# A change to a kernel

A Trainium2 kernel in raw Bass for eight cores. Each change is traced through the code before it is run; then its result is given, and at the end why.

## The inputs

From the reference program:

~~~python
kernel_name = 'mk_macaron_d1_jaxref_1024_a3c2a1'
def setup_inputs(seed: int = 0):
    np.random.seed(seed)
    _w = jnp.asarray
    def _L0_attn_setup():
        import jax, jax.numpy as jnp
        import numpy as np
        import math
        N_HEADS, D_HEAD, D_MODEL = (16, 64, 1024)
        B, S = (4, 2048)
        NEG_MASK = -100000.0
        key = jax.random.key(seed)
        ks = jax.random.split(key, 9)
        bound = math.sqrt(6.0 / (D_MODEL + D_HEAD))
        def w(k):
            return jax.random.uniform(k, (N_HEADS, D_MODEL, D_HEAD), jnp.float32, -bound, bound)
        return {'x': jax.random.normal(ks[0], (B, S, D_MODEL), jnp.float32), 'Q_w': w(ks[1]), 'Q_b': jnp.zeros((N_HEADS, D_HEAD), jnp.float32), 'K_w': w(ks[2]), 'K_b': jnp.zeros((N_HEADS, D_HEAD), jnp.float32), 'V_w': w(ks[3]), 'V_b': jnp.zeros((N_HEADS, D_HEAD), jnp.float32), 'O_w': jax.random.uniform(ks[4], (N_HEADS, D_HEAD, D_MODEL), jnp.float32, -bound, bound), 'O_b': jnp.zeros((D_MODEL,), jnp.float32)}
    _L0_attn_in = _L0_attn_setup()
    def _L0_ffn_setup():
        import jax, jax.numpy as jnp
        import numpy as np
        D_MODEL, D_FF, RANK = (1024, 4096, 256)
        B, S = (4, 4096)
        key = jax.random.key(seed)
        ks = jax.random.split(key, 7)
        return {'x': jax.random.normal(ks[0], (B, S, D_MODEL), dtype=jnp.float32), 'U1': jax.random.normal(ks[1], (D_MODEL, RANK), dtype=jnp.float32) * 0.02, 'V1': jax.random.normal(ks[2], (RANK, D_FF), dtype=jnp.float32) * 0.02, 'b1': jnp.zeros((D_FF,), dtype=jnp.float32), 'U2': jax.random.normal(ks[3], (D_FF, RANK), dtype=jnp.float32) * 0.02, 'V2': jax.random.normal(ks[4], (RANK, D_MODEL), dtype=jnp.float32) * 0.02, 'b2': jnp.zeros((D_MODEL,), dtype=jnp.float32)}
    _L0_ffn_in = _L0_ffn_setup()
    _d = {
        "L0_attn_x": _L0_attn_in["x"],
        "L0_attn_Q_w": _L0_attn_in["Q_w"],
        "L0_attn_Q_b": _L0_attn_in["Q_b"],
        "L0_attn_K_w": _L0_attn_in["K_w"],
        "L0_attn_K_b": _L0_attn_in["K_b"],
        "L0_attn_V_w": _L0_attn_in["V_w"],
        "L0_attn_V_b": _L0_attn_in["V_b"],
        "L0_attn_O_w": _L0_attn_in["O_w"],
        "L0_attn_O_b": _L0_attn_in["O_b"],
        "L0_ffn_U1": _L0_ffn_in["U1"],
        "L0_ffn_V1": _L0_ffn_in["V1"],
        "L0_ffn_b1": _L0_ffn_in["b1"],
        "L0_ffn_U2": _L0_ffn_in["U2"],
        "L0_ffn_V2": _L0_ffn_in["V2"],
        "L0_ffn_b2": _L0_ffn_in["b2"],
    }
    _x0 = _d["L0_attn_x"]
    _d["L0_attn_x"] = jax.random.normal(jax.random.fold_in(jax.random.key(seed), 1), (8, 2048, 1024), dtype=_x0.dtype)
    del _x0
    return _d
~~~

## The kernel

This version passes the check below. Parts that the changes do not touch are left out, as marked.

~~~python
import numpy as np
import ml_dtypes
import concourse.bass as bass
import concourse.mybir as mybir
from concourse.bass_utils import run_bass_kernel_spmd
F32 = mybir.dt.float32
BF16 = mybir.dt.bfloat16
AF = mybir.ActivationFunctionType
OP = mybir.AluOpType
AX = mybir.AxisListType
S = 2048
D = 1024
NM = D // 128
NP = 8
RK = 256
DF = 4096
NF = DF // 128
TC = 512
NCH = S // TC
EPS = 1e-5
KB = 1024
LAG = 3
C_B1, C_B2, C_QB, C_KB, C_OB, NCOL = 0, 32, 40, 48, 56, 64
class Signal:
    def __init__(self, name, step=1):
        self.name, self.step = name, step
        self.sem, self.n, self.value = None, 0, {}
    def begin(self, nc):
        self.sem, self.n = (nc.alloc_semaphore(self.name) if nc else None), 0
    def mark(self, key):
        self.n += self.step
        self.value[key] = self.n
        return self.sem, self.step
    def at(self, key):
        return self.sem, self.value.get(key, 0)
class Counting:
    def same(self, *args, **kw):
        return self
# ... lines 39 to 41 left out
    def __init__(self, e):
        self.e, self.seen = e, {}
    def wait_ge(self, sem, value):
        if value > self.seen.get(id(sem), 0):
            self.seen[id(sem)] = value
            self.e.wait_ge(sem, value)
def build_nc():
    nc = bass.Bass("TRN2", target_bir_lowering=False, dynamic_dma_scratch_size=2048)
    def dram(name, shape, dt=F32, kind="ExternalInput"):
        return nc.dram_tensor(name, shape, dt, kind=kind).ap()
# ... lines 52 to 70 left out
    def region(size):
        o = pos[0]
        pos[0] += size
        assert pos[0] <= 229344, pos[0]
        return o
    def at(name, shape, dt, off):
        return nc.alloc_sbuf_tensor_at(name, [128] + shape, dt, offset=off)
    R_X, R_YB, R_AT = region(64 * KB), region(32 * KB), region(32 * KB)
    R_V, R_QK, R_PT, R_W = region(24 * KB), region(24 * KB), region(8 * KB), region(16 * KB)
    R_SQ, R_RS, R_VAR = region(8 * KB), region(4 * KB), region(4 * KB)
    R_C = region(5 * KB)
# ... lines 82 to 89 left out
    cols = at("cols", [NCOL], F32, R_C + 2 * KB)
# ... lines 91 to 97 left out
    nmax = small[:, 9:17]
    ucol = small[:, 17:21]
    nbias = small[:, 21:25]
    ps = nc.alloc_psum_tensor("ps", [128, 8, 512], F32)
    u1b = at("u1b", [NM, RK], BF16, R_PT)
    v2b = at("v2b", [2, D], BF16, R_PT + 4 * KB)
    v1b = at("v1b", [8, 2, 512], BF16, R_AT)
    u2b = at("u2b", [NF, RK], BF16, R_AT + 16 * KB)
    NST = 6
    stg = at("stg", [NST, 1024], F32, R_V)
    hb = at("hb", [4, TC], BF16, R_QK)
    pb = at("pb", [2, 2, TC], BF16, R_QK + 4 * KB)
    qm = at("qm", [2, 2, TC], BF16, R_QK + 8 * KB)
    sq1 = at("sq1", [NM, TC], BF16, R_W + 8 * KB)
    V = [at(f"V{i}", [16, 2, 192], BF16, R_V + 12 * KB * i) for i in range(2)]
    QZ = [at(f"QZ{i}", [2, S], BF16, R_QK + 12 * KB * i) for i in range(2)]
    KM = [at(f"KM{i}", [S], BF16, R_QK + 12 * KB * i + 8 * KB) for i in range(2)]
    pt = at("pt", [4, 2, TC], BF16, R_PT)
    wqk = at("wqk", [2, NM, 128], BF16, R_W)
    wvb = at("wvb", [NM, 256], BF16, R_W + 4 * KB)
    wst = at("wst", [2, NM, 128], F32, R_W + 8 * KB)
    nsq_a = at("nsq_a", [4, TC], BF16, R_SQ)
    nsq_b = at("nsq_b", [4, TC], BF16, R_PT)
    LR = [at("LR0", [TC], F32, R_RS + 2 * KB), at("LR1", [TC], F32, R_VAR + 2 * KB)]
    wo = at("wo", [NM, NP, 128], BF16, R_W)
    wos = at("wos", [3, NP, 128], F32, R_V)
    xb3 = [at("xb3a", [NM, TC], BF16, R_QK + 12 * KB), at("xb3b", [NM, TC], BF16, R_V)]
    u1c = at("u1c", [NM, RK], BF16, R_QK + 20 * KB)
    pb2 = at("pb2", [2, 2, TC], BF16, R_V + 8 * KB)
    v1c = at("v1c", [8, 2, 512], BF16, R_YB)
    u2c = at("u2c", [NF, RK], BF16, R_YB + 16 * KB)
    v2c = at("v2c", [2, D], BF16, R_V + 12 * KB)
    qm2 = at("qm2", [2, 2, TC], BF16, R_V + 16 * KB)
    hb2 = at("hb2", [4, TC], BF16, R_PT)
    def flat(ap):
        return ap.rearrange("p a b -> p (a b)")
    def tiles(n, c):
        return (yb[:, c] if n < 3 else xb3[c % 2][:, :, :]), (sq1 if n == 1 and c else sq)
    plan = []
    def do(name, *args):
        plan.append((name,) + args)
    bank_n = [0]
    def main_bank():
        bank_n[0] += 1
        return 6 + bank_n[0] % 2
    def side_bank():
        return 6 + (bank_n[0] + 1) % 2
    def qk_units(p, which, ch, q="dve"):
        b = main_bank()
        for k in range(NM):
            do("qk", p, which, ch, k, b, q)
            yield
    def v_units(gr, kt0):
        b = main_bank()
        for u in range(8):
            do("v", gr, kt0, u, b)
            yield
    def o_units(c, m, b=None):
        b = main_bank() if b is None else b
        for k in range(NP):
            do("o", c, m, k, b)
            yield
    def norm_units(p, which, ch):
        do("norm", p, which, ch, side_bank())
        yield
    def bound_units(p):
        do("bound_out", p, side_bank())
        yield
    def center_units(pieces):
        do("center", tuple(pieces), side_bank())
        yield
        yield
    def qk_pieces(p):
        return [("q", p), ("k", p)]
    def v_pieces(gr):
        return [("v", gr, 0), ("v", gr, 1)]
    def mid(p, main, which):
        for u, _ in enumerate(main, 1):
            yield
            if u == 4:
                for w, ch in which:
                    yield from norm_units(p, w, ch)
    def go(units):
        for _ in units:
            pass
    extra = {}
    def put(c, s, name, *args):
        extra.setdefault(NF * c + s, []).append((name,) + args)
    def ffn_steps(n):
        g_end = NCH * NF
        for g in range(g_end + 2):
            if g < g_end:
                do("v1", n, g)
            for name, *args in extra.pop(g, []):
                if name == "go":
                    go(args[0]())
                else:
                    do(name, *args)
            if g >= 2:
                u = g - 2
                if u % NF == 1:
                    do("u2", n, u - 1)
                if u % NF:
                    do("u2", n, u)
        assert not extra
# ... lines 203 to 220 left out
        for m in range(8):
            put(c, 3 + (3 * m) // 2, "tile", 1, c - 1, m, (7, 5, 6)[m % 3])
            if m % 2:
                put(c, 3 + (3 * m) // 2, "prep", 2, c - 1, m // 2)
        put(c, 17, "stat", 2, c - 1, 7, 5)
        if c + 1 < NCH:
            for i in range(4):
                put(c, 14 + i, "prep", 1, c + 1, i)
            put(c, 20, "stat", 1, c + 1, 6, 7)
        put(c, 23, "break1", c, 5, 6)
        for m in range(8):
            put(c, 26 + (3 * m) // 4, "scale", c - 1, m)
    put(1, 9, "keep")
    put(1, 20, "v_ones", 0)
    put(2, 18, "v_ones", 1)
    put(2, 20, "q_zeros", 1)
    put(3, 1, "load_qk", 0, 0)
    put(3, 1, "load_qk", 0, 1)
    put(3, 1, "load_vb", 0)
    put(3, 1, "load_cf")
    for w in range(2):
        put(3, 6 + w, "cast_qk", 0, w)
    put(3, 14, "go", lambda: center_units(qk_pieces(0)))
    for j in range(2):
        put(3, 14, "load_v", 0, j)
        put(3, 20, "cast_v", 0, j)
    put(3, 22, "go", lambda: center_units(v_pieces(0)))
    for kt in (0, 2):
        put(3, 23, "go", lambda kt=kt: v_units(0, kt))
    for w in range(2):
        put(3, 24, "load_qk", 1, w)
    ffn_steps(1)
    do("q_zeros", 0)
    go(qk_units(0, 0, 0))
    for m in range(NM):
        do("tile", 1, 3, m, (5, 3, 4, 0, 1, 2)[m % 6])
        if m % 2:
            do("prep", 2, 3, m // 2)
    for kt in (4, 6, 8):
        go(v_units(0, kt))
    do("stat", 2, 3, 5, 3)
    do("root2")
    go(qk_units(0, 1, 0, "act"))
    go(mid(0, qk_units(0, 0, 1), [(0, 0)]))
    for m in range(NM):
        do("scale", 3, m)
    go(mid(0, qk_units(0, 1, 1, "act"), [(1, 0)]))
    go(mid(0, qk_units(0, 0, 2), [(0, 1)]))
# ... lines 269 to 276 left out
    ORDER = [(0, 0), (1, 0), (0, 1), (1, 1), (2, 0), (2, 1), (3, 0), (3, 1)]
# ... lines 278 to 283 left out
    NS = len(steps)
    pair_end = {p: max(i for i in range(NS) if steps[i][0] == p) for p in range(NP)}
# ... lines 286 to 293 left out
        def last_norm():
            yield from norms[7]
            do("bound", p + 1)
        side = dict(zip((1, 2, 4, 5, 6, 7, 8) if gr < 4 else (1, 2, 3, 4, 5, 6, 7), norms))
        after = {}
# ... lines 299 to 371 left out
    def pull(upto):
        nonlocal acc
        while acc < upto:
            if next(win, "end") == "end":
                return
            acc += 1
# ... lines 378 to 430 left out
    signals = []
    def signal(name, step=1):
        signals.append(Signal(name, step))
        return signals[-1]
# ... lines 435 to 439 left out
    kept = {n: signal("kept_" + n, 16) for n in ("v1", "u2", "u1", "v2")}
    again = {n: signal("again_" + n, 16) for n in ("v1", "u2", "u1", "v2")}
    stored = signal("stored", 16)
    u1_colsum, mean_mm, square_mm, u1_mm, v1_mm, u2_mm, v2_mm = (signal(n) for n in (
        "u1_colsum", "mean_mm", "square_mm", "u1_mm", "v1_mm", "u2_mm", "v2_mm"))
    center_mm, qk_mm, v_mm, norm_mm, bound_mm, s_mm, av_mm, o_mm = (signal(n) for n in (
        "center_mm", "qk_mm", "v_mm", "norm_mm", "bound_mm", "s_mm", "av_mm", "o_mm"))
    sq_act, mean_sq, root_ln, root, gelu, qm_act, k_act = (signal(n) for n in (
        "sq_act", "mean_sq", "root_ln", "root", "gelu", "qm_act", "k_act"))
    bound_ln, bound_root, exped, den_ln, den_inv = (signal(n) for n in (
        "bound_ln", "bound_root", "exped", "den_ln", "den_inv"))
    u1_cast, u1_ready, v1_cast, v2_cast, b2_half = (signal(n) for n in (
        "u1_cast", "u1_ready", "v1_cast", "v2_cast", "b2_half"))
    xb_dve, sq_dve, var_dve, pb_dve, qm_dve, x_add, y_dve = (signal(n) for n in (
        "xb_dve", "sq_dve", "var_dve", "pb_dve", "qm_dve", "x_add", "y_dve"))
    centered, qk_dve, nsq_dve, nmax_dve, bound_dve, nbias_dve, v_dve, attn_dve, wo_dve, x_attn = (
        signal(n) for n in ("centered", "qk_dve", "nsq_dve", "nmax_dve", "bound_dve", "nbias_dve",
                            "v_dve", "attn_dve", "wo_dve", "x_attn"))
    eps_set, u2_cast, xb_pool, sq_pool, w_cast, ones_set, zeros_set, masked, y_pool = (signal(n) for n in (
        "eps_set", "u2_cast", "xb_pool", "sq_pool", "w_cast", "ones_set", "zeros_set", "masked", "y_pool"))
    def xb_made(n, c, i):
        return (xb_pool if n == 2 and c == NCH - 1 else xb_dve).at((n, c, i))
    def sq_made(n, c, i):
        if (n, c) == (1, 0) or (n, c) == (2, NCH - 1):
            return sq_act.at((n, c, i))
        return (sq_dve if n == 1 else sq_pool).at((n, c, i))
    def y_made(c, m):
        return (y_pool if c == NCH - 1 and m % 2 else y_dve).at((c, m))
    def root_made(n, c):
        if n == 1:
            return root.at((1, c - 1) if c else (1, -1))
        if n == 2:
            return root.at((1, c + 1))
        return root.at((3, c))
    def qk_made(p, which, ch):
        return (k_act if which == 1 and p == 0 else qk_dve).at((p, which, ch))
    def pt_made(i):
        return (masked if steps[i][3] >= steps[i][4] - 2 else exped).at(i)
    def sq_before(n, c):
        if n == 1:
            return (1, c - 1) if c > 1 else None
        if n == 2:
            return (2, c - 1) if c else (1, 0)
        return (3, c - 1) if c else None
    STG = [("u1", 0), ("u1", 1)] + [(k, j) for j in range(8) for k in ("v1", "u2")] + [("v2", 0), ("v2", 1)]
    SLOT = {key: n % NST for n, key in enumerate(STG)}
    STG_CAST = {"u1": u1_ready, "v1": v1_cast, "u2": u2_cast, "v2": v2_cast}
    PIECE = {("q", p): (0, wqk[:, 0]) for p in range(NP)} | {("k", p): (1, wqk[:, 1]) for p in range(NP)} | {
        ("v", gr, j): (j, wvb[:, :, 128 * j:128 * (j + 1)]) for gr in range(4) for j in range(2)}
    FFN = {1: (u1b, v1b, u2b, v2b, hb, pb, qm), 3: (u1c, v1c, u2c, v2c, hb2, pb2, qm2)}
    def tensor(e):
        w = Waiter(e)
        freed = {}
        def bank(b):
            if b in freed:
                sig, key = freed[b]
                w.wait_ge(*sig.at(key))
        def sums(n, c, b, src, sig):
            for k in range(NM):
                if sig is mean_mm:
                    w.wait_ge(*xb_made(n, c, k // 2))
                else:
                    w.wait_ge(*sq_made(n, c, k // 2))
                i = e.matmul(ps[:, b, :], ones, src[:, k, :], start=(k == 0), stop=(k == NM - 1))
            i.then_inc(*sig.mark((n, c)))
        def u1_half(n, c, m, b):
            bank(b)
            if n == 1:
                w.wait_ge(*u1_ready.at(1))
            else:
                w.wait_ge(*again["u1"].at(0))
            u1 = FFN[n][0]
            for k in range(NM):
                i = e.matmul(ps[:, b, :], u1[:, k, 128 * m:128 * (m + 1)], tiles(n, c)[0][:, k, :],
                             start=(k == 0), stop=(k == NM - 1))
            i.then_inc(*u1_mm.mark((n, c, m)))
            freed[b] = pb_dve, (n, c, m)
# ... lines 517 to 522 left out
        def first_sums(i, b, src):
            for k in (2 * i, 2 * i + 1):
                mm = e.matmul(ps[:, b, :], ones, src[:, k, :], start=(k == 0), stop=(k == NM - 1))
            return mm
        for i in range(4):
            w.wait_ge(*xb_dve.at((1, 0, i)))
            mm = first_sums(i, 5, yb[:, 0])
            if i == 3:
                mm.then_inc(*mean_mm.mark((1, 0)))
                w.wait_ge(*sq_act.at((1, 0, i)))
                first_sums(i, 6, sq).then_inc(*square_mm.mark((1, 0)))
            w.wait_ge(*u1_ready.at(1))
            for m in range(2):
# ... lines 536 to 538 left out
                if i == 3:
                    mm.then_inc(*u1_mm.mark((1, 0, m)))
            if i < 3:
                w.wait_ge(*sq_act.at((1, 0, i)))
# ... lines 543 to 545 left out
        for name, *a in plan:
# ... lines 547 to 580 left out
            elif name == "tile":
# ... lines 582 to 591 left out
                e.matmul(ps[:, b, :], v2[:, 1, 128 * m:128 * (m + 1)], qmn[:, c % 2, 1, :],
                         start=False, stop=True).then_inc(*v2_mm.mark((n, c, m)))
                freed[b] = x_add, (n, c, m)
            elif name == "stat":
# ... lines 596 to 623 left out
            elif name == "center":
                pieces, b = a
                for n, key in enumerate(pieces):
                    w.wait_ge(*w_cast.at(key))
                    bank(b)
                    for k in range(NM):
# ... lines 630 to 633 left out
            elif name == "qk":
                p, which, ch, k, b, q = a
                if k == 0:
                    w.wait_ge(*centered.at(("qk"[which], p)))
                    for m in range(NM):
                        w.wait_ge(*y_made(ch, m))
# ... lines 640 to 644 left out
            elif name == "norm":
                p, which, ch, b = a
                w.wait_ge(*nsq_dve.at((p, which, ch)))
                bank(b)
                nsq = nsq_b if p == 0 else nsq_a
                e.matmul(ps[:, b, :], blk2, nsq[:, NSQ[p, which, ch] % 4, :],
                         start=True, stop=True).then_inc(*norm_mm.mark((p, which, ch)))
                freed[b] = nmax_dve, (p, which, ch)
            elif name == "bound_out":
# ... lines 654 to 658 left out
                e.matmul(ps[:, b, 1:2], sel[:, 1, :], ucol[:, 3:4],
                         start=True, stop=True).then_inc(*bound_mm.mark(p))
                freed[b] = nbias_dve, p
            elif name == "v":
                gr, kt0, u, b = a
                if u == 0:
                    w.wait_ge(*centered.at(("v", gr, 1)))
                    for m in range(NM):
                        w.wait_ge(*y_made(kt0 // 4, m))
                    bank(b)
                kt = kt0 + u // 4
                o, t = 256 * (u // 4), 128 * (kt % 4)
                for k in (2 * (u % 4), 2 * (u % 4) + 1):
                    i = e.matmul(ps[:, b, o:o + 256], yb[:, kt // 4, k, t:t + 128], wvb[:, k, :],
                                 start=(k == 0), stop=(k == NM - 1))
                if u == 7:
                    i.then_inc(*v_mm.mark((gr, kt0)))
                    freed[b] = v_dve, (gr, kt0)
            elif name == "s":
                i = a[0]
                p, c, h, r, n, it = steps[i]
                s, sl = (p + 1) % 2, i % 2
                lo = 256 if r == n - 1 else 0
                for which in range(2):
                    for ch in range(4):
                        w.wait_ge(*qk_made(p, which, ch))
                if i >= 2:
                    w.wait_ge(*exped.at(i - 2))
                else:
                    bank(2 * sl)
                    bank(2 * sl + 1)
                for j in range(2):
                    kt = 2 * r + j
                    mm = e.matmul(ps[:, 2 * sl + j, lo:TC], KM[s][:, 128 * kt:128 * (kt + 1)],
                                  QZ[s][:, h, TC * c + lo:TC * (c + 1)], start=True, stop=True)
                mm.then_inc(*s_mm.mark(i))
                freed[2 * sl] = freed[2 * sl + 1] = exped, i
            elif name == "av":
                i = a[0]
                p, c, h, r, n, it = steps[i]
                gr, pr = p // 2, p % 2
                b = 4 + it % 2
                if r == 0:
                    bank(b)
                w.wait_ge(*pt_made(i))
                w.wait_ge(*v_dve.at((gr, 2 * r)))
                w.wait_ge(*ones_set.at(1))
                for j in range(2):
                    kt = 2 * r + j
                    lo = max(0, 128 * (kt - 4 * c))
                    mm = e.matmul(ps[:, b, lo:TC], V[gr % 2][:, kt, pr, 64 * h:64 * h + 128], pt[:, i % 4, j, lo:TC],
                                  start=(kt == 0), stop=(kt == 4 * c + 3), skip_group_check=True)
                mm.then_inc(*av_mm.mark(i))
                freed[b] = attn_dve, (p, c, h)
            elif name == "o":
                c, m, k, b = a
                if k == 0:
                    w.wait_ge(*wo_dve.at(m))
                    bank(b)
                for h in range(2):
                    w.wait_ge(*attn_dve.at((k, c, h)))
                i = e.matmul(ps[:, b, :], wo[:, m, k, :], attn[:, c, k, :], start=(k == 0), stop=(k == NP - 1))
                if k == NP - 1:
                    i.then_inc(*o_mm.mark((c, m)))
                    freed[b] = x_attn, (c, m)
    def scalar(e):
        w = Waiter(e)
        def mean_square(n, c):
            s = 1 if n == 2 else 0
            w.wait_ge(*mean_mm.at((n, c)))
            if n == 2:
                for m in range(NM):
                    w.wait_ge(*y_made(c - 1, m))
            else:
                w.wait_ge(*pb_dve.at((n, c - 1, 1)))
            e.activation(rstd[:, s, :], ps[:, MEAN_BANK[n, c], :], AF.Square).then_inc(*mean_sq.mark((n, c)))
        def inverse(lo, hi, key):
            e.activation(var[:, lo:hi, :], var[:, lo:hi, :], AF.Ln, bias=epsc).then_inc(*root_ln.mark(key))
            w.wait_ge(*root_ln.at(key))
            e.activation(rstd[:, lo:hi, :], var[:, lo:hi, :], AF.Exp, scale=-0.5).then_inc(*root.mark(key))
        w.wait_ge(*eps_set.at(0))
        e.activation(small[:, 25:26], epsc, AF.Ln)
        for i in range(4):
# ... lines 742 to 748 left out
        for name, *a in plan:
            if name == "v1":
# ... lines 751 to 753 left out
                if n == 1 or g >= 4:
                    w.wait_ge(*u2_mm.at((n, g - 4)))
                else:
                    w.wait_ge(*av_mm.at(NS - 1))
                w.wait_ge(*ld_cols.at(0))
                e.activation(FFN[n][4][:, g % 4, :], ps[:, g % 3, :], AF.Gelu_apprx_tanh,
                             bias=cols[:, C_B1 + fc:C_B1 + fc + 1]).then_inc(*gelu.mark((n, g)))
            elif name == "u2":
                n, g = a
                c, fc = divmod(g, NF)
                if fc == NF - 1:
                    w.wait_ge(*u2_mm.at((n, g)))
                    if c >= 2:
                        w.wait_ge(*v2_mm.at((n, c - 2, NM - 1)))
                    elif n == 3:
                        w.wait_ge(*av_mm.at(NS - 1))
# ... lines 770 to 789 left out
                inverse(lo, hi, (1, c))
            elif name == "root2":
                w.wait_ge(*var_dve.at((2, NCH - 1)))
                inverse(1, 2, (1, NCH))
            elif name == "root3":
                w.wait_ge(*var_dve.at((3, 0)))
                inverse(0, 1, (3, 0))
            elif name == "break3":
                c = a[0]
                w.wait_ge(*var_dve.at((3, c + 1)))
                inverse(0, 1, (3, c + 1))
            elif name == "qk":
                p, which, ch, k, b, q = a
                if k == NM - 1 and q == "act":
                    w.wait_ge(*qk_mm.at((p, which, ch)))
                    w.wait_ge(*zeros_set.at((1, 1)))
                    e.activation(KM[1][:, TC * ch:TC * (ch + 1)], ps[:, b, :], AF.Identity,
                                 bias=cols[:, C_KB + p:C_KB + p + 1]).then_inc(*k_act.mark((p, which, ch)))
            elif name == "bound":
                p = a[0]
                w.wait_ge(*bound_dve.at((p, 2)))
                e.activation(ucol[:, 3:4], ucol[:, 2:3], AF.Ln).then_inc(*bound_ln.mark(p))
                w.wait_ge(*bound_ln.at(p))
                e.activation(ucol[:, 3:4], ucol[:, 3:4], AF.Exp, scale=0.5).then_inc(*bound_root.mark(p))
            elif name == "s":
                i = a[0]
                p, c, h, r, n, it = steps[i]
                lo = 256 if r == n - 1 else 0
                w.wait_ge(*s_mm.at(i))
                if i >= 4:
                    w.wait_ge(*av_mm.at(i - 4))
                else:
                    for key in ("v1", "u2", "u1", "v2"):
                        w.wait_ge(*kept[key].at(0))
                w.wait_ge(*nbias_dve.at(p))
                e.activation(pt[:, i % 4, :, lo:TC], ps[:, 2 * (i % 2):2 * (i % 2) + 2, lo:TC], AF.Exp,
                             bias=nbias[:, 2 * (p % 2) + h:2 * (p % 2) + h + 1],
                             scale=0.125).then_inc(*exped.mark(i))
            elif name == "av":
                i = a[0]
                p, c, h, r, n, it = steps[i]
                if r == n - 1:
                    q = it % 2
                    w.wait_ge(*av_mm.at(i))
                    if it >= 2:
                        w.wait_ge(*attn_dve.at(UNIT[it - 2]))
                    else:
                        for m in range(NM):
# ... lines 838 to 840 left out
            elif name == "invert":
                p, c, h, r, n, it = steps[a[0]]
                half = LR[it % 2][64 * h:64 * h + 64, :]
                w.wait_ge(*den_ln.at((p, c, h)))
                e.activation(half, half, AF.Exp, scale=-1.0).then_inc(*den_inv.mark((p, c, h)))
    def vector(e):
        w = Waiter(e)
        def cast_x(n, c, i):
            xb = tiles(n, c)[0]
            e.tensor_copy(xb[:, 2 * i:2 * i + 2, :], x[:, c, 2 * i:2 * i + 2, :]).then_inc(*xb_dve.mark((n, c, i)))
        def variance(n, c):
            s = 1 if n == 2 else 0
            w.wait_ge(*mean_sq.at((n, c)))
            w.wait_ge(*square_mm.at((n, c)))
            e.tensor_tensor(var[:, s, :], ps[:, SQUARE_BANK[n, c], :], rstd[:, s, :],
                            OP.subtract).then_inc(*var_dve.mark((n, c)))
        def scale_p(n, c, m, b):
            w.wait_ge(*u1_mm.at((n, c, m)))
            w.wait_ge(*root_made(n, c))
            if c >= 2:
                w.wait_ge(*v1_mm.at((n, NF * (c - 1) - 1)))
            elif n == 3:
                for j in range(5, 8):
                    w.wait_ge(*wo_dve.at(j))
            e.tensor_tensor(FFN[n][5][:, c % 2, m, :], ps[:, b, :], rstd[:, 0, :],
                            OP.mult).then_inc(*pb_dve.mark((n, c, m)))
        for i in range(2):
            w.wait_ge(*ld_stg[SLOT["u1", i]].at(("u1", i)))
            e.tensor_copy(flat(u1b[:, 4 * i:4 * i + 4, :]), stg[:, i, :]).then_inc(*u1_cast.mark(i))
        w.wait_ge(*ld_x[0][0].at(0))
        cast_x(1, 0, 0)
        w.wait_ge(*u1_colsum.at(0))
        for i in range(2):
            e.tensor_tensor(u1b[:, 4 * i:4 * i + 4, :], stg[:, i, :].rearrange("p (c r) -> p c r", c=4),
                            ps[:, 0:1, 0:RK].broadcast_to([128, 4, RK]),
                            OP.subtract).then_inc(*u1_ready.mark(i))
        for i in range(1, 4):
            w.wait_ge(*ld_x[0][i].at(0))
            cast_x(1, 0, i)
        variance(1, 0)
        def cast_v1(j):
            w.wait_ge(*ld_stg[SLOT["v1", j]].at(("v1", j)))
            e.tensor_copy(flat(v1b[:, j]), stg[:, SLOT["v1", j], :]).then_inc(*v1_cast.mark(j))
        cast_v1(0)
        for m in range(2):
            scale_p(1, 0, m, (7, 3)[m])
        w.wait_ge(*ld_cols.at(0))
        e.tensor_scalar(b2h, cols[:, C_B2:C_B2 + 8], 0.5, None, OP.mult).then_inc(*b2_half.mark(0))
        u1_bank = {}
        for name, *a in plan:
            if name == "u2":
                n, g = a
                c, fc = divmod(g, NF)
                if fc == NF - 1:
                    w.wait_ge(*u2_mm.at((n, g)))
                    if c >= 2:
                        w.wait_ge(*v2_mm.at((n, c - 2, NM - 1)))
                    elif n == 3:
                        w.wait_ge(*av_mm.at(NS - 1))
                    e.tensor_scalar(FFN[n][6][:, c % 2, 0, :], ps[:, 3, :], 0.5, None,
                                    OP.mult).then_inc(*qm_dve.mark((n, c)))
            elif name == "cast_w":
                cast_v1(a[0])
            elif name == "cast_v2":
                for r in range(2):
                    w.wait_ge(*ld_stg[SLOT["v2", r]].at(("v2", r)))
                    e.tensor_copy(v2b[:, r, :], stg[:, SLOT["v2", r], :]).then_inc(*v2_cast.mark(r))
            elif name == "prep":
                n, c, i = a
                if n == 1:
# ... lines 911 to 915 left out
                    t = yb[:, c, 2 * i:2 * i + 2, :]
                    e.tensor_tensor(sq1[:, 2 * i:2 * i + 2, :], t, t, OP.mult).then_inc(*sq_dve.mark((n, c, i)))
                elif n == 2 and c < NCH - 1:
                    w.wait_ge(*x_add.at((1, c, 2 * i + 1)))
                    w.wait_ge(*u1_mm.at((1, c, 1)))
                    cast_x(n, c, i)
                elif n == 3:
                    w.wait_ge(*x_attn.at((c, 2 * i + 1)))
                    if c == 0:
                        w.wait_ge(*s_mm.at(pair_end[6]))
                    elif c == 1:
                        for j in range(5, 8):
                            w.wait_ge(*wo_dve.at(j))
                    else:
                        w.wait_ge(*u1_mm.at((3, c - 2, 1)))
# ... lines 931 to 950 left out
            elif name == "tile":
                n, c, m, b = a
                w.wait_ge(*v2_mm.at((n, c, m)))
                w.wait_ge(*b2_half.at(0))
                e.scalar_tensor_tensor(x[:, c, m, :], ps[:, b, :], b2h[:, m:m + 1], x[:, c, m, :],
                                       OP.add, OP.add).then_inc(*x_add.mark((n, c, m)))
            elif name == "scale":
                c, m = a
                if c < NCH - 1 or m % 2 == 0:
# ... lines 960 to 963 left out
                    e.tensor_tensor(yb[:, c, m, :], x[:, c, m, :], rstd[:, 1, :],
                                    OP.mult).then_inc(*y_dve.mark((c, m)))
            elif name == "center":
                pieces, b = a
                w.wait_ge(*center_mm.at(pieces))
                for n, key in enumerate(pieces):
                    slot, dst = PIECE[key]
                    e.tensor_tensor(dst, wst[:, slot],
                                    ps[:, b:b + 1, 128 * n:128 * n + 128].broadcast_to([128, NM, 128]),
                                    OP.subtract).then_inc(*centered.mark(key))
            elif name == "qk":
                p, which, ch, k, b, q = a
                if k < NM - 1:
                    continue
                s, csl = (p + 1) % 2, slice(TC * ch, TC * (ch + 1))
                n = NSQ[p, which, ch] % 4
                nsq = nsq_b if p == 0 else nsq_a
                if q == "dve":
                    w.wait_ge(*qk_mm.at((p, which, ch)))
                    if p < 2:
                        w.wait_ge(*zeros_set.at((s, 1)))
                    else:
                        w.wait_ge(*s_mm.at(pair_end[p - 2]))
                    w.wait_ge(*ld_cols.at(0))
                    if which == 0:
                        for h in range(2):
                            r = slice(64 * h, 64 * h + 64)
                            i = e.tensor_scalar(QZ[s][r, h, csl], ps[r, b, :], cols[r, C_QB + p:C_QB + p + 1],
                                                None, OP.add)
                    else:
                        i = e.tensor_scalar(KM[s][:, csl], ps[:, b, :], cols[:, C_KB + p:C_KB + p + 1], None, OP.add)
                    i.then_inc(*qk_dve.mark((p, which, ch)))
                w.wait_ge(*qk_made(p, which, ch))
                if NSQ[p, which, ch] < 4:
                    for key in ("v1", "u2", "u1", "v2"):
                        w.wait_ge(*kept[key].at(0))
                else:
                    w.wait_ge(*norm_mm.at(NSQ_KEY[NSQ[p, which, ch] - 4]))
                if which == 0:
                    for h in range(2):
                        r = slice(64 * h, 64 * h + 64)
                        i = e.tensor_tensor(nsq[r, n, :], QZ[s][r, h, csl], QZ[s][r, h, csl], OP.mult)
                else:
                    i = e.tensor_tensor(nsq[:, n, :], KM[s][:, csl], KM[s][:, csl], OP.mult)
                i.then_inc(*nsq_dve.mark((p, which, ch)))
            elif name == "norm":
                p, which, ch, b = a
                w.wait_ge(*norm_mm.at((p, which, ch)))
                j = 4 * which + ch
                e.tensor_reduce(nmax[:, j:j + 1], ps[:, b, :], AX.X, OP.max).then_inc(*nmax_dve.mark((p, which, ch)))
            elif name == "bound":
                p = a[0]
                w.wait_ge(*nmax_dve.at((p, 1, 3)))
                e.tensor_reduce(ucol[:, 0:2], nmax.rearrange("p (a b) -> p a b", a=2), AX.X,
                                OP.max).then_inc(*bound_dve.mark((p, 0)))
                w.wait_ge(*bound_dve.at((p, 0)))
                e.scalar_tensor_tensor(ucol[:, 2:3], ucol[:, 0:1], 1e-12, ucol[:, 1:2],
                                       OP.max, OP.mult).then_inc(*bound_dve.mark((p, 1)))
                w.wait_ge(*bound_dve.at((p, 1)))
                e.tensor_scalar(ucol[:, 2:3], ucol[:, 2:3], 1e-30, None, OP.max).then_inc(*bound_dve.mark((p, 2)))
            elif name == "bound_out":
                p, b = a
                w.wait_ge(*bound_mm.at(p))
                if p >= 2:
                    w.wait_ge(*exped.at(pair_end[p - 2]))
                e.tensor_copy(nbias[:, 2 * (p % 2):2 * (p % 2) + 2], ps[:, b, 0:2]).then_inc(*nbias_dve.mark(p))
            elif name == "v":
                gr, kt0, u, b = a
                if u == 7:
                    w.wait_ge(*v_mm.at((gr, kt0)))
                    if gr < 2:
                        w.wait_ge(*ones_set.at(1))
                    else:
                        w.wait_ge(*av_mm.at(pair_end[2 * gr - 3]))
                    w.wait_ge(*ld_vb.at((gr, 1)))
                    dst = V[gr % 2][:, kt0:kt0 + 2, :, :].rearrange("p t a (h d) -> p (t a) h d", h=3)[:, :, 0:3:2, :]
                    e.tensor_tensor(dst, ps[:, b, :].rearrange("p (a h d) -> p a h d", a=4, h=2),
                                    vbr[:, :].rearrange("p (a h d) -> p a h d", a=4, h=2),
                                    OP.add).then_inc(*v_dve.mark((gr, kt0)))
            elif name == "multiply":
                p, c, h, r, n, it = steps[a[0]]
                vr = slice(64 * h, 64 * h + 64)
                w.wait_ge(*den_inv.at((p, c, h)))
                for key in ("v1", "u2", "u1", "v2"):
                    w.wait_ge(*kept[key].at(0))
                e.tensor_tensor(attn[vr, c, p, :], ps[vr, 4 + it % 2, :], LR[it % 2][vr, :],
                                OP.mult).then_inc(*attn_dve.mark((p, c, h)))
            elif name == "wo":
                m = a[0]
# ... lines 1053 to 1055 left out
                w.wait_ge(*v_mm.at((3, 14)))
                e.tensor_copy(wo[:, m], wos[:, m % 3]).then_inc(*wo_dve.mark(m))
            elif name == "o":
                c, m, k, b = a
                if k == NP - 1:
                    w.wait_ge(*o_mm.at((c, m)))
                    w.wait_ge(*ld_cols.at(0))
                    e.scalar_tensor_tensor(x[:, c, m, :], ps[:, b, :], cols[:, C_OB + m:C_OB + m + 1], x[:, c, m, :],
                                           OP.add, OP.add).then_inc(*x_attn.mark((c, m)))
    def gpsimd(e):
        w = Waiter(e)
        def cast_u2(j):
            w.wait_ge(*ld_stg[SLOT["u2", j]].at(("u2", j)))
            e.tensor_copy(flat(u2b[:, 4 * j:4 * j + 4, :]), stg[:, SLOT["u2", j], :]).then_inc(*u2_cast.mark(j))
        def cast_weight(key):
            slot, dst = PIECE[key]
            e.tensor_copy(dst, wst[:, slot]).then_inc(*w_cast.mark(key))
        e.memset(epsc, EPS).then_inc(*eps_set.mark(0))
        cast_u2(0)
        for name, *a in plan:
            if name == "cast_w":
                cast_u2(a[0])
            elif name == "prep":
# ... lines 1079 to 1081 left out
                if (n, c) == (2, NCH - 1):
                    w.wait_ge(*x_add.at((1, c, 2 * i + 1)))
                    w.wait_ge(*u1_mm.at((1, c, 1)))
                    e.tensor_copy(t, x[:, c, 2 * i:2 * i + 2, :]).then_inc(*xb_pool.mark((n, c, i)))
                elif n > 1:
                    w.wait_ge(*xb_dve.at((n, c, i)))
                    if sq_before(n, c):
                        w.wait_ge(*square_mm.at(sq_before(n, c)))
                    else:
                        for key in NSQ_KEY[-4:]:
                            w.wait_ge(*norm_mm.at(key))
                    e.tensor_tensor(sqn[:, 2 * i:2 * i + 2, :], t, t, OP.mult).then_inc(*sq_pool.mark((n, c, i)))
            elif name == "scale":
                c, m = a
                if c == NCH - 1 and m % 2:
                    w.wait_ge(*root_made(2, c))
                    w.wait_ge(*mean_mm.at((2, c)))
                    for i in range(4):
                        w.wait_ge(*sq_made(2, c, i))
                    e.tensor_tensor(yb[:, c, m, :], x[:, c, m, :], rstd[:, 1, :],
                                    OP.mult).then_inc(*y_pool.mark((c, m)))
            elif name == "v_ones":
                for key in STG[-NST:]:
                    w.wait_ge(*STG_CAST[key[0]].at(key[1]))
                e.memset(V[a[0]][:, :, :, 64:128], 1.0).then_inc(*ones_set.mark(a[0]))
            elif name == "q_zeros":
                s = a[0]
                if s == 0:
                    w.wait_ge(*u2_mm.at((1, NCH * NF - 1)))
                    w.wait_ge(*gelu.at((1, NCH * NF - 1)))
                    w.wait_ge(*w_cast.at(("v", 0, 1)))
                else:
                    w.wait_ge(*ones_set.at(1))
                w.wait_ge(*sq_pool.at((2, s and 1 or 2, 3)))
                for h in range(2):
                    if h:
                        w.wait_ge(*zeros_set.at((s, 0)))
                    e.memset(QZ[s][64 - 64 * h:128 - 64 * h, h, :], 0.0).then_inc(*zeros_set.mark((s, h)))
                w.wait_ge(*zeros_set.at((s, 1)))
            elif name == "cast_qk":
                p, which = a
                key = ("qk"[which], p)
                w.wait_ge(*ld_wst[which].at(key))
                if p:
                    w.wait_ge(*qk_mm.at((p - 1, which, NCH - 1)))
                cast_weight(key)
            elif name == "cast_v":
                gr, j = a
                w.wait_ge(*ld_wst[j].at(("v", gr, j)))
                if gr:
                    w.wait_ge(*v_mm.at((gr - 1, 14)))
                cast_weight(("v", gr, j))
            elif name == "s":
                i = a[0]
                p, c, h, r, n, it = steps[i]
                if r >= n - 2:
                    f = 0 if r == n - 2 else 2
                    v = pt[:, i % 4, :, :].rearrange("p a (b t) -> p (a b) t", t=128)[:, f:f + 6:5, :]
                    w.wait_ge(*exped.at(i))
                    e.tensor_tensor(v, v, mask, OP.mult).then_inc(*masked.mark(i))
    def sync(e):
        w = Waiter(e)
        staged = []
        stood = {}
        def load_x(c, i):
            e.dma_start(x[:, c, 2 * i:2 * i + 2, :], d_x[c, :, 2 * i:2 * i + 2, :]).then_inc(*ld_x[c][i].mark(0))
        def stage(key, src):
            n = len(staged)
            if n >= NST:
                was = STG[n - NST]
                w.wait_ge(*STG_CAST[was[0]].at(was[1]))
            assert STG[n] == key
            staged.append(key)
            e.dma_start(stg[:, n % NST, :], src).then_inc(*ld_stg[n % NST].mark(key))
        def load_w(j):
            stage(("v1", j), flat(d_v1[j]))
            stage(("u2", j), flat(d_u2[j]))
        def load_weight(key, src):
            slot = PIECE[key][0]
            if slot in stood:
                w.wait_ge(*centered.at(stood[slot]))
            else:
                w.wait_ge(*square_mm.at((1, NCH - 1)))
            stood[slot] = key
            e.dma_start(wst[:, slot], src).then_inc(*ld_wst[slot].mark(key))
        def load_wo(m):
            if m >= 3:
                w.wait_ge(*wo_dve.at(m - 3))
            w.wait_ge(*av_mm.at(pair_end[5]))
            e.dma_start(wos[:, m % 3], d_wo[m]).then_inc(*ld_wos[m % 3].mark(m))
        e.dma_start(cbf[:, :, :], d_cb).then_inc(*ld_cb.mark(0))
        for i in range(2):
            stage(("u1", i), flat(d_u1[i]))
        for i in range(4):
            load_x(0, i)
        e.dma_start(cols[:, :], d_cols).then_inc(*ld_cols.mark(0))
        for j in range(4):
            load_w(j)
        for i in range(2):
            load_x(1, i)
        for name, *a in plan:
# ... lines 1183 to 1189 left out
            elif name == "keep":
                w.wait_ge(*v1_cast.at(7))
                w.wait_ge(*u2_cast.at(7))
                w.wait_ge(*u1_ready.at(1))
                w.wait_ge(*v2_cast.at(1))
                e.dma_start(s_v1, v1b[:, :, :, :]).then_inc(*kept["v1"].mark(0))
                e.dma_start(s_u2, u2b[:, :, :]).then_inc(*kept["u2"].mark(0))
                e.dma_start(s_u1, u1b[:, :, :]).then_inc(*kept["u1"].mark(0))
                e.dma_start(s_v2, v2b[:, :, :]).then_inc(*kept["v2"].mark(0))
            elif name == "load_qk":
                p, which = a
# ... lines 1201 to 1204 left out
            elif name == "load_vb":
                gr = a[0]
                if gr:
                    w.wait_ge(*v_dve.at((gr - 1, 14)))
                for j in range(2):
                    e.dma_start(vbr[:, 256 * j:256 * (j + 1)],
# ... lines 1211 to 1238 left out
    MEAN_BANK, SQUARE_BANK = {(1, 0): 5}, {(1, 0): 6}
    NSQ, NSQ_KEY = {}, []
    UNIT = {it: (p, c, h) for p, c, h, r, n, it in steps}
# ... lines 1242 to 1265 left out
    def proj(w):
        w = w.transpose(1, 0, 2).reshape(NM, 128, NP, 128)
        return np.ascontiguousarray(w.transpose(2, 1, 0, 3))
    cols = np.zeros((128, NCOL), np.float32)
# ... lines 1270 to 1283 left out
        u1=c(f("ffn_U1").reshape(2, 4, 128, RK).transpose(0, 2, 1, 3)),
        v1=c(f("ffn_V1").reshape(2, 128, 8, 512).transpose(2, 1, 0, 3)),
        u2=c(f("ffn_U2").reshape(8, 4, 128, RK).transpose(0, 2, 1, 3)),
        v2=c(f("ffn_V2").reshape(2, 128, D)),
        wq=proj(f("attn_Q_w")), wk=proj(f("attn_K_w")), wv=proj(f("attn_V_w")),
        wo=c(f("attn_O_w").reshape(NP, 128, NM, 128).transpose(2, 1, 0, 3)),
        cols=cols, vb=c(f("attn_V_b").reshape(1, D)),
        cbf=cbf.astype(ml_dtypes.bfloat16), cf=cf)
    return [dict(common, x=c(x[b].reshape(NCH, TC, NM, 128).transpose(0, 3, 2, 1))) for b in range(8)]
def kernel(**inputs):
    in_maps = host_inputs(inputs)
    nc = build_nc()
    res = run_bass_kernel_spmd(nc, in_maps, core_ids=list(range(8)))
    out = np.empty((8, S, D), np.float32)
    for b in range(8):
        out[b] = res.results[b]["out"].transpose(0, 3, 2, 1).reshape(S, D)
    return out
~~~

## The check

Each version is built for the chip and then run in the instruction-level simulator with its race detector on. The run must end, and the outputs must be finite and agree with the reference within bounds. A version can fail by a data race, a semaphore race, a deadlock, NaN or inf, wrong values, a read of memory that it has not written, or a refusal by the build. The simulator fills memory that was never written with NaN and refuses most reads of bytes that still belong to an earlier tile.

## Change 1, to the kernel above

~~~diff
--- before.py
+++ after.py
@@ -110,8 +110,10 @@
     qm = at("qm", [2, 2, TC], BF16, R_QK + 8 * KB)
     sq1 = at("sq1", [NM, TC], BF16, R_W + 8 * KB)
     V = [at(f"V{i}", [16, 2, 192], BF16, R_V + 12 * KB * i) for i in range(2)]
-    QZ = [at(f"QZ{i}", [2, S], BF16, R_QK + 12 * KB * i) for i in range(2)]
-    KM = [at(f"KM{i}", [S], BF16, R_QK + 12 * KB * i + 8 * KB) for i in range(2)]
+    QD = [at(f"QD{i}", [2, S], BF16, R_QK + 12 * KB * i) for i in range(2)]
+    KX = [at(f"KX{i}", [S], BF16, R_QK + 12 * KB * i + 8 * KB) for i in range(2)]
+    qk_a = at("qk_a", [2, TC], BF16, R_SQ + 4 * KB)
+    qk_b = at("qk_b", [2, TC], BF16, R_PT + 4 * KB)
     pt = at("pt", [4, 2, TC], BF16, R_PT)
     wqk = at("wqk", [2, NM, 128], BF16, R_W)
     wvb = at("wvb", [NM, 256], BF16, R_W + 4 * KB)
@@ -233,7 +235,6 @@
     put(1, 9, "keep")
     put(1, 20, "v_ones", 0)
     put(2, 18, "v_ones", 1)
-    put(2, 20, "q_zeros", 1)
     put(3, 1, "load_qk", 0, 0)
     put(3, 1, "load_qk", 0, 1)
     put(3, 1, "load_vb", 0)
@@ -250,7 +251,6 @@
     for w in range(2):
         put(3, 24, "load_qk", 1, w)
     ffn_steps(1)
-    do("q_zeros", 0)
     go(qk_units(0, 0, 0))
     for m in range(NM):
         do("tile", 1, 3, m, (5, 3, 4, 0, 1, 2)[m % 6])
@@ -452,11 +452,11 @@
         "u1_cast", "u1_ready", "v1_cast", "v2_cast", "b2_half"))
     xb_dve, sq_dve, var_dve, pb_dve, qm_dve, x_add, y_dve = (signal(n) for n in (
         "xb_dve", "sq_dve", "var_dve", "pb_dve", "qm_dve", "x_add", "y_dve"))
-    centered, qk_dve, nsq_dve, nmax_dve, bound_dve, nbias_dve, v_dve, attn_dve, wo_dve, x_attn = (
-        signal(n) for n in ("centered", "qk_dve", "nsq_dve", "nmax_dve", "bound_dve", "nbias_dve",
+    centered, qk_dve, placed, nsq_dve, nmax_dve, bound_dve, nbias_dve, v_dve, attn_dve, wo_dve, x_attn = (
+        signal(n) for n in ("centered", "qk_dve", "placed", "nsq_dve", "nmax_dve", "bound_dve", "nbias_dve",
                             "v_dve", "attn_dve", "wo_dve", "x_attn"))
-    eps_set, u2_cast, xb_pool, sq_pool, w_cast, ones_set, zeros_set, masked, y_pool = (signal(n) for n in (
-        "eps_set", "u2_cast", "xb_pool", "sq_pool", "w_cast", "ones_set", "zeros_set", "masked", "y_pool"))
+    eps_set, u2_cast, xb_pool, sq_pool, w_cast, ones_set, masked, y_pool = (signal(n) for n in (
+        "eps_set", "u2_cast", "xb_pool", "sq_pool", "w_cast", "ones_set", "masked", "y_pool"))
     def xb_made(n, c, i):
         return (xb_pool if n == 2 and c == NCH - 1 else xb_dve).at((n, c, i))
     def sq_made(n, c, i):
@@ -681,16 +681,16 @@
                 lo = 256 if r == n - 1 else 0
                 for which in range(2):
                     for ch in range(4):
-                        w.wait_ge(*qk_made(p, which, ch))
+                        w.wait_ge(*placed.at((p, which, ch)))
                 if i >= 2:
                     w.wait_ge(*exped.at(i - 2))
                 else:
                     bank(2 * sl)
                     bank(2 * sl + 1)
                 for j in range(2):
-                    kt = 2 * r + j
-                    mm = e.matmul(ps[:, 2 * sl + j, lo:TC], KM[s][:, 128 * kt:128 * (kt + 1)],
-                                  QZ[s][:, h, TC * c + lo:TC * (c + 1)], start=True, stop=True)
+                    half = slice(64 * j, 64 * j + 64)
+                    mm = e.matmul(ps[:, 2 * sl + j, lo:TC], KX[s][half, 128 * (2 * r + h):128 * (2 * r + h + 1)],
+                                  QD[s][half, h, TC * c + lo:TC * (c + 1)], start=True, stop=True)
                 mm.then_inc(*s_mm.mark(i))
                 freed[2 * sl] = freed[2 * sl + 1] = exped, i
             elif name == "av":
@@ -802,8 +802,11 @@
                 p, which, ch, k, b, q = a
                 if k == NM - 1 and q == "act":
                     w.wait_ge(*qk_mm.at((p, which, ch)))
-                    w.wait_ge(*zeros_set.at((1, 1)))
-                    e.activation(KM[1][:, TC * ch:TC * (ch + 1)], ps[:, b, :], AF.Identity,
+                    if NSQ[p, which, ch] >= 2:
+                        w.wait_ge(*placed.at(NSQ_KEY[NSQ[p, which, ch] - 2]))
+                    for key in ("v1", "u2", "u1", "v2"):
+                        w.wait_ge(*kept[key].at(0))
+                    e.activation(qk_b[:, NSQ[p, which, ch] % 2, :], ps[:, b, :], AF.Identity,
                                  bias=cols[:, C_KB + p:C_KB + p + 1]).then_inc(*k_act.mark((p, which, ch)))
             elif name == "bound":
                 p = a[0]
@@ -976,36 +979,41 @@
                 if k < NM - 1:
                     continue
                 s, csl = (p + 1) % 2, slice(TC * ch, TC * (ch + 1))
-                n = NSQ[p, which, ch] % 4
-                nsq = nsq_b if p == 0 else nsq_a
+                num = NSQ[p, which, ch]
+                n = num % 4
+                nsq, plain = (nsq_b, qk_b[:, num % 2, :]) if p == 0 else (nsq_a, qk_a[:, num % 2, :])
+                if num < 4:
+                    for key in ("v1", "u2", "u1", "v2"):
+                        w.wait_ge(*kept[key].at(0))
                 if q == "dve":
                     w.wait_ge(*qk_mm.at((p, which, ch)))
-                    if p < 2:
-                        w.wait_ge(*zeros_set.at((s, 1)))
-                    else:
-                        w.wait_ge(*s_mm.at(pair_end[p - 2]))
                     w.wait_ge(*ld_cols.at(0))
-                    if which == 0:
-                        for h in range(2):
-                            r = slice(64 * h, 64 * h + 64)
-                            i = e.tensor_scalar(QZ[s][r, h, csl], ps[r, b, :], cols[r, C_QB + p:C_QB + p + 1],
-                                                None, OP.add)
-                    else:
-                        i = e.tensor_scalar(KM[s][:, csl], ps[:, b, :], cols[:, C_KB + p:C_KB + p + 1], None, OP.add)
-                    i.then_inc(*qk_dve.mark((p, which, ch)))
+                    if num >= 2:
+                        w.wait_ge(*placed.at(NSQ_KEY[num - 2]))
+                    col = (C_KB if which else C_QB) + p
+                    e.tensor_scalar(plain, ps[:, b, :], cols[:, col:col + 1], None,
+                                    OP.add).then_inc(*qk_dve.mark((p, which, ch)))
                 w.wait_ge(*qk_made(p, which, ch))
-                if NSQ[p, which, ch] < 4:
-                    for key in ("v1", "u2", "u1", "v2"):
-                        w.wait_ge(*kept[key].at(0))
-                else:
-                    w.wait_ge(*norm_mm.at(NSQ_KEY[NSQ[p, which, ch] - 4]))
+                if p >= 2:
+                    w.wait_ge(*s_mm.at(pair_end[p - 2]))
+                elif p == 1:
+                    w.wait_ge(*gelu.at((1, NCH * NF - 1)))
+                    w.wait_ge(*u2_mm.at((1, NCH * NF - 1)))
+                    w.wait_ge(*v2_mm.at((1, NCH - 1, NM - 1)))
                 if which == 0:
                     for h in range(2):
-                        r = slice(64 * h, 64 * h + 64)
-                        i = e.tensor_tensor(nsq[r, n, :], QZ[s][r, h, csl], QZ[s][r, h, csl], OP.mult)
+                        for half in range(2):
+                            i = e.tensor_copy(QD[s][64 * half:64 * half + 64, h, csl], plain[64 * h:64 * h + 64, :])
                 else:
-                    i = e.tensor_tensor(nsq[:, n, :], KM[s][:, csl], KM[s][:, csl], OP.mult)
-                i.then_inc(*nsq_dve.mark((p, which, ch)))
+                    to = KX[s][:, csl].rearrange("p (r h t) -> p r h t", r=2, h=2)
+                    of = plain.rearrange("p (r j t) -> p r j t", r=2, j=2)
+                    for h in range(2):
+                        for half in range(2):
+                            i = e.tensor_copy(to[64 * half:64 * half + 64, :, h, :], of[64 * h:64 * h + 64, :, half, :])
+                i.then_inc(*placed.mark((p, which, ch)))
+                if num >= 4:
+                    w.wait_ge(*norm_mm.at(NSQ_KEY[num - 4]))
+                e.tensor_tensor(nsq[:, n, :], plain, plain, OP.mult).then_inc(*nsq_dve.mark((p, which, ch)))
             elif name == "norm":
                 p, which, ch, b = a
                 w.wait_ge(*norm_mm.at((p, which, ch)))
@@ -1104,20 +1112,6 @@
                 for key in STG[-NST:]:
                     w.wait_ge(*STG_CAST[key[0]].at(key[1]))
                 e.memset(V[a[0]][:, :, :, 64:128], 1.0).then_inc(*ones_set.mark(a[0]))
-            elif name == "q_zeros":
-                s = a[0]
-                if s == 0:
-                    w.wait_ge(*u2_mm.at((1, NCH * NF - 1)))
-                    w.wait_ge(*gelu.at((1, NCH * NF - 1)))
-                    w.wait_ge(*w_cast.at(("v", 0, 1)))
-                else:
-                    w.wait_ge(*ones_set.at(1))
-                w.wait_ge(*sq_pool.at((2, s and 1 or 2, 3)))
-                for h in range(2):
-                    if h:
-                        w.wait_ge(*zeros_set.at((s, 0)))
-                    e.memset(QZ[s][64 - 64 * h:128 - 64 * h, h, :], 0.0).then_inc(*zeros_set.mark((s, h)))
-                w.wait_ge(*zeros_set.at((s, 1)))
             elif name == "cast_qk":
                 p, which = a
                 key = ("qk"[which], p)
~~~

### Trace

1. The hunks, in order.
 - Buffers: `QZ`/`KM` become `QD`/`KX` at the same offsets. New are `qk_a` [2,512] BF16 (2 KiB) at `R_SQ + 4 * KB` and `qk_b` (2 KiB) at `R_PT + 4 * KB`.
 - Plan: both `q_zeros` entries go.
 - Signals: `placed` is added and `zeros_set` removed.
 - PE "s": it waits on `placed`; each j contracts over 64 partitions `half`, into bank `2 * sl + j`.
 - ACT "qk": it writes `qk_b[num % 2]` instead of `KM[1]`, waiting on `placed` of num-2 and on the four `kept`.
 - DVE "qk": bias add into `plain`, then four copies into `QD` or `KX`, `placed`, then the square into `nsq`.
 - Pool: the `q_zeros` branch goes.

2. Do the indices of the new score product agree? For K, `of` splits 512 columns as (r=2, j=2, t=128) and `to` as (r=2, h=2, t=128). The copy puts rows 64h..64h+63 of tile 2r+half at partitions 64·half, column block 2r+h. The matmul for j reads `KX[s][half, 128 * (2 * r + h) ...]`, which is head h, tile 2r+j. For Q, `QD[s][64*half.., h, csl]` holds head h in both halves. Trip r=0, h=1, j=1 reads columns 128..255 of partitions 64..127: head 1, key tile 1. Last, r=7, h=1: columns 1920..2047, in bounds. Every byte of `QD` and `KX` read is written: two heads by two halves by four chunks, so the zeros are no longer needed.

3. Are the 64-row operands legal on PE? Both start at partition 0 or 64 and agree with each other. The tensor-engine page of the Trainium skill allows matmuls on separate row groups to run together; the PSUM page warns about different row tiles writing one bank. Here j=0 goes to bank 2·sl and j=1 to 2·sl+1, so the two tiles of a step never share a bank. Step i+2 returns to the banks after `exped.at(i - 2)` in its own numbering. `s_mm` sits on the j=1 matmul, and the skill says matmuls complete in program order. This closes.

4. Are the copies legal on DVE? Each has one SBUF input and one output, 64 partitions starting at 0 or 64, so the hang clause for two inputs in different quadrants does not apply. The square's two inputs are the same AP.

5. `QD[1]`/`KX[1]` occupy R_QK+12..24 KiB. `hb`, `pb` and `qm` occupy R_QK+0..12 KiB, so p=0 does not touch them. p=1 writes slot 0 and waits on `gelu`, `u2_mm` and `v2_mm.at((1, NCH - 1, NM - 1))`, which cover the last readers of `hb`, `pb` and `qm`. For p≥2, `s_mm.at(pair_end[p - 2])` covers the previous tenant. This replaces the waits that left with `q_zeros`.

6. `qk_a`: R_SQ+4..6 KiB, inside `sq` (8 KiB) and beside `nsq_a` (R_SQ+0..4 KiB). Its first writer is p=1 on DVE. The n=2 squares end with `square_mm` (2,3), which `variance` waits on, and "root2" is planned before later p=0 work. At the other end, Pool's n=3 squares wait on `norm_mm` of the last four `NSQ_KEY`. Each of those follows `nsq_dve`, the last read of `plain`. Closed as far as printed lines show.

7. Reuse of `plain` slots: the wait is on `placed` of num-2, but the square of num-2 reads `plain` after `placed` is marked. Can ACT overwrite it? DVE writers follow that square behind a DVE wait that covers it: on `qk_dve` of num-1, or, where ACT made num-1, on `norm_mm` of num-2. For ACT, num 3 is (0,1,1), reusing the slot of num 1, (0,1,0). The plan runs `mid(0, qk_units(0, 1, 1, "act"), [(1, 0)])`: after unit 4 PE does "norm" (0,1,0), which waits on `nsq_dve` of num 1. Units 5 to 8 and so `qk_mm` of num 3 follow. The square is therefore over. Later trips have left-out plan lines.

8. `qk_b`: R_PT+4..6 KiB. `v2b` is [2,1024] BF16 at `R_PT + 4 * KB`, 4 KiB. Slot 0 (1 KiB) is exactly `v2b[:, 0, 0:512]`; slot 1 is `v2b[:, 0, 512:1024]`. Who still reads `v2b` when slot 0 is first written?

9. The plan after `ffn_steps(1)` is `go(qk_units(0, 0, 0))`, then `do("tile", 1, 3, m, ...)` for m=0..7. So the last FFN-1 tiles come after the first qk unit. The "tile" branch multiplies `v2[:, 1, 128 * m:...]` with `qmn`; its choice of `v2` for n=1 is left out. The only other V2 buffer is `v2c` in R_V+12 KiB, named with the set for n=3, and `v2b` is what DVE casts the V2 weights into at "cast_v2", so n=1 reads `v2b`.

10. DVE at unit (0,0,0), num=0: it waits on the four `kept` at 0, on `qk_mm.at((0,0,0))` and on `ld_cols`. `num >= 2` is false, so there is no further wait. It then writes `plain = qk_b[:, 0, :]`. `kept["v2"]` says that the DMA to DRAM has read `v2b`; it says nothing of PE's tile reads.

11. Could PE's tile reads be ordered with that write some other way? PE's qk matmuls come first in its queue, and the tile matmuls follow straight on. `qk_mm` rises before tile m=0 even issues. Nothing DVE has waited on by then comes from a tile (1,3,m), and no `v2_mm` (1,3,·) precedes the write. In the other direction, tile m=0 needs `qm`, made at "u2" earlier on both engines, and bank 5, freed earlier. Tiles 0 to 5 use banks 5,3,4,0,1,2; only m=6 and 7 reuse a bank of this group, through `x_add`. Tiles 0..3 read columns 0..511 of row 0, the overwritten bytes. The wait on `v2_mm.at((1, NCH - 1, NM - 1))` stands under `elif p == 1` and after the `plain` write, so it does not help.

12. Does the old code share this hazard? The former p=0 writes before the tiles went to `QZ[1]` in R_QK and to `nsq_b` at R_PT+0..4 KiB, which overlaps `u1b`, whose n=1 reads are over. Neither touched `v2b`. Slot 1 is safe: num 1 is planned after all tiles and needs a later `qk_mm`.

13. Weighing: the layout, the PE row halves and the other new buffers hold. The DVE write into `qk_b` slot 0 and the PE reads of `v2b` by tiles (1,3,0..3) are unordered on every schedule, as both hang only on the end of the first qk unit. If the write lands first, chunk 3 also gets finite wrong weights, but the race detector should report the unordered pair first. The forecast is a data race on R_PT+4 KiB.

Verdict before the run: it fails with a data race (chance of passing: 4 in 100).

### Result

The version failed with a data race.

~~~text
RaceCondition: Single-core race (core 0)
WRITE(qk_b_70) without proper synchronization with prior op READ(v2b_55) which is PE instruction #817, but this WRITE is only synchronized with PE instructions through #816.
Prior Instruction I-1392 :  PE Matmult out=[dt.float32@ps_set+2560:[[4096, 128], [1, 512]]] in=[dt.bfloat16@qm_61_set+1024:[[2048, 128], [1, 512]], dt.bfloat16@v2b_55_set:[[2048, 128], [1, 128]]] start_tensor_calc=True stop_tensor_calc=False tile_size=(128, 128) tile_position=(0, 0) 
Current Instruction I-8454 : DVE TensorScalarPtr out=[dt.bfloat16@qk_b_70_set:[[1024, 128], [1, 512]]] in=[dt.float32@ps_set+3584:[[4096, 128], [1, 512]], dt.float32@cols_51_set+40:[[64, 128], [1, 1]]] op0=AluOpType.add reverse0=False op1=AluOpType.bypass reverse1=False apply_transpose=False is_tensor_scalar_addr=False is_scalar_tensor_tensor=False is_tensor_tensor_scan=False negate_second_output=False  update:S[qk_dve]++1
~~~

## Trying a fix

Steps 8 to 11 found this fault. PE #817 is tile (1,3,0), reading `v2b` columns 0..127 of row 0 into bank 5; #816 ends the qk unit in bank 7, all that the DVE bias add into `qk_b` slot 0 awaits. A repair needs `v2_mm` of tile 3.

~~~diff
--- before.py
+++ after.py
@@ -804,5 +804,5 @@
                     w.wait_ge(*qk_mm.at((p, which, ch)))
                     if NSQ[p, which, ch] >= 2:
-                        w.wait_ge(*placed.at(NSQ_KEY[NSQ[p, which, ch] - 2]))
+                        w.wait_ge(*nsq_dve.at(NSQ_KEY[NSQ[p, which, ch] - 2]))
                     for key in ("v1", "u2", "u1", "v2"):
                         w.wait_ge(*kept[key].at(0))
@@ -991,4 +991,6 @@
                     if num >= 2:
                         w.wait_ge(*placed.at(NSQ_KEY[num - 2]))
+                    elif num == 0:
+                        w.wait_ge(*v2_mm.at((1, NCH - 1, 3)))
                     col = (C_KB if which else C_QB) + p
                     e.tensor_scalar(plain, ps[:, b, :], cols[:, col:col + 1], None,
~~~

Slot 0 holds exactly what tiles 0 to 3 read. Their banks 5, 3, 4, 0 need only work planned earlier, so DVE can wait; waiting for tile 7 would deadlock, since tile 6 needs `x_add` of tile 0. ACT now waits for the square that last reads its `qk_b` slot, instead of `placed`, so the left-out plan lines no longer matter there. The row-half products and 64-row copies are still unrun, and a second fault may hide there. Chance of passing: 82 in 100.

The patched version passed the check.

The pass confirms that the wait on tile 3 removes the race and builds no deadlock; the patched version was not run on a chip. It cures the fault and gives up the overlap of the first bias add with tiles 0 to 3. The `nsq_dve` hunk adds order, and no run tested it alone. "all that the DVE bias add into `qk_b` slot 0 awaits" holds for PE alone: `kept` and `ld_cols` are awaited too. "A repair needs `v2_mm`" is too strong: planning the unit after tile 3 would order it as well. "Slot 0 holds exactly what tiles 0 to 3 read" is true of row 0 of `v2b` only: these tiles also read row 1, which lies outside `qk_b`.

## Why change 1 failed

The deciding rule is in the code and the message: an overwrite by another engine must be ordered after the read, for instance by a wait on the reader's increment or on that of a later compute instruction of the reader's engine, made directly or through other work that the overwrite follows. Before the change the p=0 "qk" branch wrote nothing into the bytes of `v2b`, so these lines needed no such wait. The Trainium skill's overview page calls unsynchronised access by independent engines a real hazard, so a chip could read wrong V2 weights (not run).

The trace in hindsight. The forecast was right, and by the reported cause. Steps 8 to 11 decided it. One sentence of step 11 is too strong: `qk_mm` need not rise before tile m=0 issues, since PE takes the next matmul while the last one drains. The step needs only that the increment does not depend on the tile, and that holds.

Step 9 inferred `v2b` for n=1 because the choice in "tile" is left out; the message's operand confirms it. Step 13's pair is confirmed for tile 0, the only tile that the message names; the address follows from the printed offsets. Its words "both hang only on the end of the first qk unit" are loose: the tile follows that unit in PE's queue without waiting for `qk_mm`, and the write also awaits `kept` and `ld_cols`. Step 6 leans partly on left-out plan lines, and step 7 leaves later trips open.

The patched version keeps `qk_a`, DVE's `placed` waits and the 64-row matmuls, so its pass clears those in the simulator only. It replaces ACT's `placed` wait by one on `nsq_dve`, so its pass does not show whether the old wait was enough on the later trips of step 7.

To carry over. When a change adds a scratch buffer at a hand-chosen offset, list the old tenant's readers, wherever the plan puts them, and check that the new buffer's first write to their bytes is ordered after each. A wait on a matmul issued before those readers, or on a DMA's copy of the tenant that was started without waiting for them, does not order them.
